# A change to a kernel

A Trainium2 kernel in raw Bass. Each change is traced through the code before it is run; then its result is given, and at the end why.

## The inputs

From the reference program:

~~~python
kernel_name = 'mk_decoder_preln_d2_seqx_r8_c795b5'
~~~

The reference program's inputs, by name, type and shape:

~~~text
x: float32 [4, 256, 256]
ctx_512: float32 [4, 512, 64]
L0_attn_q1_w: float32 [256, 256]
L0_attn_k1_w: float32 [256, 256]
L0_attn_q2_w: float32 [256, 256]
L0_attn_k2_w: float32 [256, 256]
L0_attn_v_w: float32 [256, 256]
L0_attn_o_w: float32 [256, 256]
L0_attn_lambda_param: float32 [16]
L0_xattn_Wq: float32 [2048, 256]
L0_xattn_w_kc_q: float32 [16, 128, 192]
L0_xattn_w_kc_kv: float32 [16, 128, 64]
L0_xattn_W_qr: float32 [16, 192, 64]
L0_xattn_W_kr: float32 [16, 64, 64]
L0_xattn_Wo: float32 [256, 2048]
L0_ffn_gate_weight: float32 [64, 256]
L0_ffn_inv_mapping: int32 [8, 8]
L0_ffn_mask_up_W: float32 [8, 256, 8]
L0_ffn_gate_W: float32 [8, 176, 256]
L0_ffn_gate_qa: float32 [8, 8, 8, 256]
L0_ffn_gate_qb: float32 [8, 8, 176, 8]
L0_ffn_gate_scale: float32 [8, 176]
L0_ffn_up_W: float32 [8, 176, 256]
L0_ffn_up_qa: float32 [8, 8, 8, 256]
L0_ffn_up_qb: float32 [8, 8, 176, 8]
L0_ffn_up_scale: float32 [8, 176]
L0_ffn_down_W: float32 [8, 256, 176]
L0_ffn_down_qa: float32 [8, 8, 8, 176]
L0_ffn_down_qb: float32 [8, 8, 256, 8]
L0_ffn_down_scale: float32 [8, 256]
L0_ffn_sh_gate_W: float32 [352, 256]
L0_ffn_sh_up_W: float32 [352, 256]
L0_ffn_sh_down_W: float32 [256, 352]
L1_attn_W_in: float32 [1024, 256]
L1_attn_conv_w: float32 [512, 1, 4]
L1_attn_conv_b: float32 [512]
L1_attn_W_out: float32 [256, 512]
L1_attn_W_mlp1: float32 [1024, 256]
L1_attn_W_mlp2: float32 [256, 1024]
L1_xattn_Wq: float32 [2048, 256]
L1_xattn_w_kc_q: float32 [16, 128, 192]
L1_xattn_w_kc_kv: float32 [16, 128, 64]
L1_xattn_W_qr: float32 [16, 192, 64]
L1_xattn_W_kr: float32 [16, 64, 64]
L1_xattn_Wo: float32 [256, 2048]
L1_ffn_w_gate: float32 [704, 256]
L1_ffn_w_up: float32 [704, 256]
L1_ffn_w_down: float32 [256, 704]
L1_ffn_up_reorder_index: int32 [256]
L1_ffn_down_reorder_index: int32 [704]
~~~

## The kernel

This version passes the check below. Parts that the changes do not touch are left out, as marked.

~~~python
from contextlib import ExitStack
import concourse.bass as bass
from concourse import mybir
P = 128
NB, S, D = 4, 256, 256
T = NB * S
TB = S // P
NT = T // P
KD = D // P
H = 16
HD = D // H
LC = 512
LT = LC // P
DC, DCQ, R, KH = 64, 192, 64, 128
# ... lines 15 to 18 left out
FI = 704
FC = (FI + P - 1) // P
FH = FI // 2
# ... lines 22 to 69 left out
def schedule():
    ev = []
    add = lambda *e: ev.append(e)
    n = NB * H
    def folds(layer, c, part):
        if part == 0:
            add("fold_n", layer, c)
        elif part == 1 and layer == 0:
            add("fold_l", c)
        elif part == 2 and layer == 0:
            add("fold_z", c)
        elif part in (1, 2):
            add("fold_y", c, part - 1)
        elif part == 3:
            add("fold_u", layer, c)
    add("norm", "A", 0)
    add("scale", "A", 0)
# ... lines 87 to 89 left out
    for i in range(n + 6):
        b, at = divmod(i, H)
# ... lines 92 to 99 left out
        if 1 <= i <= n:
            add("a_inverse", i - 1)
            add("a_scale", i - 1)
# ... lines 103 to 107 left out
        if i >= 21 and (i - 21) % H == 0:
            add("scale", "B", (i - 21) // H)
        if b + 1 < NB:
            if at == 2:
                add("norm", "A", b + 1)
            elif at == 3:
                add("scale", "A", b + 1)
            elif at == 5:
                add("xt", "A", b + 1)
            elif at == 10:
# ... lines 118 to 122 left out
        if i < NB:
            add("rope", i)
# ... lines 125 to 127 left out
    def at(unit, *events):
        forward.setdefault(unit, []).extend(events)
    def quantised(units, b):
        for k, e in zip(units, [("f_quant", b, part) for part in range(4)] + [("f_xt", b), ("f_sel", b)]):
            at(k, e)
    def tile(m, base, gates, ups, rest):
        for x in range(2):
            at(base + gates[x], ("f_g", m, x))
            at(base + ups[x], ("f_u", m, x))
        names = ("f_silu", "f_product", "f_scale", "f_rescale", "f_exponent", "f_sum", "f_round", "f_t", "f_y", "f_add")
# ... lines 138 to 148 left out
    tile(5, 63, *paired, (1,))
    last = NB - 1
    at(62, ("f_quant", last, 0, 0))
    at(63, ("f_quant", last, 1, 0))
    at(64, ("f_quant", last, 2, 0), ("f_quant", last, 3, 0))
# ... lines 154 to 167 stand in the diff
        if L == 0:
            add("xt", "B", 0)
            add("kv_turn", L, 0)
            for p in range(ahead):
                add("x_q", *divmod(p, H // 2))
        for i in range(n + 8):
            if i % H == 4 and i // H + 1 < NB:
                add("xt", "BE"[L], i // H + 1)
            if i < n:
                add("x_scores", L, i)
            if 3 <= i < n + 3:
                add("x_turn", L, i - 3, 0)
                add("x_turn", L, i - 3, 1)
            if i < n:
                add("x_exp", L, i)
            if 1 <= i <= n:
                add("x_norm", L, i - 1)
            if i >= 6 and i % 2 == 0 and i - 6 < (n, n - H)[L]:
                add("x_heads", L, (i - 6) // 2)
            if L == 1 and n - H <= i - 4 < n:
                add("x_heads", L, *placed(L, i - 4))
            p = i // 2 + ahead
            b, g = divmod(p, H // 2)
            if L == 0 and i % 2 == 1 and p < n // 2:
                add("x_q", b, g)
            if L == 1 and i % 2 == 1 and p <= n // 2:
# ... lines 194 to 196 left out
            if L == 1 and i % 2 == 0 and ahead < p <= n // 2:
                add("r_g", *divmod(p - 1, H // 2), 1)
            whole = (NB, NB - 1)[L]
            if i >= 21 and (i - 21) % H == 0 and (i - 21) // H < whole:
                add("x_out", L, (i - 21) // H, 0)
# ... lines 202 to 215 stand in the diff
                for e in gating((i - 22) // H).get((i - 22) % H, ()):
                    add(*e)
            if L == 1:
                for e in forward.pop(i, ()):
                    add(*e)
# ... lines 221 to 224 left out
    last = [e for es in gating(NB - 1).values() for e in es]
    shared = [("m_sg", 0), ("m_su", 0), ("m_sg", 1), ("m_su", 1), ("m_sy", 0), ("m_sg", 2), ("m_su", 2), ("m_sy", 1),
              ("m_sg", 3), ("m_su", 3), ("m_sy", 2), ("m_sy", 3)]
    after = {1: last[0:1], 2: last[1:2], 3: last[2:4], 5: last[4:5], 6: last[5:7], 9: last[7:8]}
# ... lines 229 to 233 left out
    both = lambda kind, b: [("norm", kind, b), ("scale", kind, b)]
    inner = {30: both("D", 0) + both("G", 0), 31: [("xt", "G", 0), ("d_x", 0)],
             32: [("d_conv", 0, 0), ("d_z", 0), ("norm", "D", 1), ("d_conv", 0, 1), ("scale", "D", 1),
                  ("norm", "G", 1), ("d_conv", 0, 2), ("scale", "G", 1)],
             33: [("xt", "G", 1), ("d_x", 1), ("d_conv", 0, 3), ("d_silu", 0)],
             34: [("d_gate", 0), ("d_conv", 1, 0), ("d_z", 1), ("norm", "D", 2), ("d_conv", 1, 1), ("scale", "D", 2),
                  ("norm", "G", 2), ("d_conv", 1, 2), ("scale", "G", 2)],
             35: [("d_out", 0), ("xt", "G", 2), ("d_x", 2), ("norm", "H", 0), ("d_conv", 1, 3), ("scale", "H", 0),
                  ("d_silu", 1)],
             36: [("d_z", 2), ("norm", "D", 3), ("d_conv", 2, 0), ("scale", "D", 3), ("norm", "G", 3),
                  ("d_conv", 2, 1), ("scale", "G", 3), ("d_gate", 1)]}
    prepare = {i: [] for i in range(len(m) + 5)}
    prepare[0].append(("w_start",))
    prepare[0].append(("w_table",))
    prepare[1].append(("w_count",))
    for what, first in ((0, 0), (1, 2), (2, 4), (3, 11)):
        for c in range(FC):
            prepare[first + c // 3].append(("w_fetch", what, c))
    rest = [("w_dmax",), ("w_dall",)] + [("w_quant", 2, p) for p in range(4)]
    for k, e in enumerate(rest):
        prepare[5 + k].append(e)
    for a in range(2):
        rest = [("w_quant", a, p) for p in range(6)] + [("w_turn", a), ("w_gather", a, 0), ("w_gather", a, 1),
# ... lines 257 to 277 left out
    rest = [("xt", "H", 0), ("d_m1", 0, 0), ("d_m1", 0, 1),
            ("d_out", 1), ("norm", "H", 1), ("d_conv", 2, 2), ("scale", "H", 1), ("d_conv", 2, 3),
            ("xt", "G", 3), ("d_x", 3), ("d_silu", 2), ("d_m2", 0), ("norm", "E", 0), ("d_conv", 3, 0), ("scale", "E", 0),
            ("d_z", 3), ("d_conv", 3, 1), ("d_gate", 2), ("d_conv", 3, 2),
            ("xt", "H", 1), ("d_m1", 1, 0), ("d_conv", 3, 3), ("d_silu", 3), ("d_m1", 1, 1),
            ("d_out", 2), ("norm", "H", 2), ("scale", "H", 2), ("fold", 0, 0), ("fold", 0, 1), ("d_gate", 3),
            ("d_m2", 1), ("norm", "E", 1), ("scale", "E", 1), ("xt", "H", 2), ("d_m1", 2, 0), ("d_m1", 2, 1),
            ("d_out", 3), ("norm", "H", 3), ("scale", "H", 3), ("fold", 0, 2), ("xt", "E", 0), ("kv_turn", 1, 0),
            ("fold", 0, 3), ("d_m2", 2), ("norm", "E", 2), ("r_g", 0, 0, 0), ("scale", "E", 2), ("fold", 1, 0),
# ... lines 287 to 289 left out
            ("scale", "E", 3), ("fold", 2, 1), ("r_g", 0, 3, 1), ("fold", 2, 2), ("fold", 2, 3),
# ... lines 291 to 320 left out
def decoder(nc, d, out):
# ... lines 322 to 325 left out
    last, attention = [{}, {}], True
# ... lines 327 to 343 left out
    norm_no = {e[1:]: n for n, e in enumerate(e for e in steps if e[0] == "norm")}
# ... lines 345 to 347 left out
    with ExitStack() as ctx:
        def sb(name, shape, dt=F32):
            return ctx.enter_context(nc.sbuf_tensor(name, shape, dt))
        def sem(name):
            return ctx.enter_context(nc.semaphore(name))
        X = sb("X", [P, NT, D])
        XN = sb("XN", [P, NT, D])
# ... lines 355 to 357 left out
        stats = sb("stats", [P, 2, TB, 6])
        mv = sb("mv", [P, 2, TB, 2])
        rstd = sb("rstd", [P, 2, 2, TB])
# ... lines 361 to 365 left out
        def halfwords(e, *dims):
            tensor, start = area(slot_of[e])
            return carve_as(psum[tensor], start, BF16, *dims)
# ... lines 369 to 402 left out
        L = carve(fold, 5632, 4, DC)
# ... lines 404 to 426 left out
        w_mask = sb("w_mask", [P, D])[:, :]
# ... lines 428 to 437 left out
        f_X = carve(flat_staged, o, 2, TB, D); o += 1024
# ... lines 439 to 444 left out
        f_TQ = carve_as(flat_staged, o, BF16, 2, FI); o += FI
        f_TT = carve_as(flat_staged, o, BF16, 2, FC, P); o += FC * P
        f_Y = carve(flat_staged, o, 2, D); o += 512
        f_T = [carve(work, at, FI) for at in (16896, 17600, 18304)]
        f_E = [carve(work, at, FI) for at in (19008, 19712, 14848)]
        f_s = sb("f_s", [P, 2, 3, NT])
# ... lines 451 to 465 left out
        m_E = carve(work, o, NT, NX); o += 512
        m_sc = carve(work, o, NT, NX + 2); o += 528
        m_rep = carve(work, o, NT, NX + 2); o += 528
        m_wd = carve(work, o, NT, NX); o += 512
        o = 16896
        m_wdT = carve(work, o, T, rows=NX); o += 1024
        m_flat = carve(work, o, NT, NX); o += 512
        m_val = carve(work, o, NT, NX); o += 512
        m_ex = carve(work, o, NT, NX); o += 512
        m_w = carve(work, o, NT, NX); o += 512
        m_t8 = carve(work, o, NT, 8); o += 64
        m_mx = carve(work, o, NT, NE); o += 64
        m_sum = carve(work, o, NT, NE); o += 64
        m_rsum = carve(work, o, NT, NE); o += 64
        m_nm = carve(work, o, NT); o += 8
        m_rs = carve(work, o, NT); o += 8
        m_r = carve(work, o, NT); o += 8
# ... lines 483 to 489 left out
        m_scal = carve(work, o, NT, NE); o += 64
# ... lines 491 to 512 left out
        norm_stats = sem("norm_stats")
        norm_rstd = sem("norm_rstd")
        normed = sem("normed")
# ... lines 516 to 536 left out
        w_quantised = sem("w_quantised")
        f_xq_ready = sem("f_xq_ready")
        f_silu = sem("f_silu")
        f_product = sem("f_product")
        f_inverse = sem("f_inverse")
        f_scaled = sem("f_scaled")
# ... lines 543 to 549 stand in the diff
        expert_loaded = [sem(f"expert_loaded{f}") for f in range(NE)]
        expert_scaled = sem("expert_scaled")
        m_sel_ready = sem("m_sel_ready")
        m_max_ready = sem("m_max_ready")
        m_wd_ready = sem("m_wd_ready")
# ... lines 555 to 564 left out
        def full(eng, e):
            eng.wait_ge(slot_full[slot_of[e]], use_of[e] + 1)
        def free(ins, e):
            ins.then_inc(slot_free[slot_of[e]], 1)
        def taken(eng, e):
            eng.wait_ge(slot_free[slot_of[e]], use_of[e] + 1)
# ... lines 571 to 587 left out
        def _(sp):
            sp.dma_start(X[:, 0:TB, :], d["x"][0].rearrange("(t p) d -> p t d", p=P)).then_inc(x_loaded[0], 16)
# ... lines 590 to 592 left out
            sp.dma_start(X[:, TB:2 * TB, :], d["x"][1].rearrange("(t p) d -> p t d", p=P)).then_inc(x_loaded[1], 16)
# ... lines 594 to 597 left out
            for b in range(2, NB):
                sp.dma_start(X[:, TB * b:TB * b + TB, :], d["x"][b].rearrange("(t p) d -> p t d", p=P))\
# ... lines 600 to 640 left out
                    sp.dma_start(r_cos, d["r_cos"]).then_inc(r_tables, 16)
                    sp.dma_start(r_sin, d["r_sin"]).then_inc(r_tables, 16)
            for b in range(NB - 1):
                sp.wait_ge(x_done, TB * (b + 1))
                sp.dma_start(out[b].rearrange("(t p) d -> p t d", p=P), X[:, TB * b:TB * b + TB, :])\
# ... lines 646 to 652 stand in the diff
        def _(pool):
            pool.memset(neg_half[:, :], -0.5).then_inc(half_set, 1)
            pool.memset(a_V, 0.0).then_inc(a_v_zeroed, 1)
            pool.wait_ge(half_set, 1)
            steps_done = [0]
            def norm(e):
                _, kind, b, *t = e
                n = norm_no[e[1:]]
                ts = slice(t[0], t[0] + 1) if t else slice(0, TB)
                pool.wait_ge(norm_stats, n + 1)
                if kind in "GH":
                    ins = pool.tensor_scalar(rstd[:, n % 2, 0, :], mv[:, n % 2, :, 1], 1e-24, 1.0 / D,
                                             ALU.max, ALU.mult)
                else:
                    ins = pool.tensor_scalar(rstd[:, n % 2, 0, ts], mv[:, n % 2, ts, 1], EPS, None, ALU.add)
# ... lines 668 to 670 left out
                pool.tensor_tensor(rstd[:, n % 2, 1, ts], rstd[:, n % 2, 0, ts], neg_half[:, ts], ALU.pow)\
                    .then_inc(norm_rstd, 1)
            def rope(e):
# ... lines 674 to 692 left out
            def w_start(e):
                full(pool, ("m_wt", NB - 1))
                for a in range(2):
                    pool.memset(w_W[:, a, FC - 1, :], 0.0).then_inc(w_zeroed, 1)
            def w_fetch(e):
                _, what, c = e
                n = min(P, FI - c * P)
# ... lines 700 to 704 left out
                elif what == 1:
# ... lines 706 to 709 left out
                else:
                    a, name = ((0, "f_gate"), (1, "f_up"))[what - 2]
                    pool.wait_ge(w_chained, 16 * FC)
                    if what == 3 and c == 0:
                        pool.wait_ge(w_quantised, 1)
                        pool.memset(w_W[:, 0, FC - 1, :], 0.0).then_inc(w_zeroed, 1)
# ... lines 716 to 719 left out
            def w_dall(e):
                pool.wait_ge(w_dmax_ready, 1)
                pool.partition_all_reduce(w_drow, w_tmp[:, 0, :], P, RMAX).then_inc(w_dall_ready, 1)
            def f_product_(e):
                n = e[1]
                if n >= TB * (NB - 1):
                    return
                for x in range(2):
                    taken(pool, ("f_u", n, x))
                pool.wait_ge(f_silu, n + 1)
# ... lines 730 to 741 stand in the diff
                i = e[1]
                pool.wait_ge(a_inverted, i + 1)
                if i >= 4:
                    full(pool, ("a_turn", i - 4))
# ... lines 746 to 752 stand in the diff
                if e[0] in tail:
                    tail[e[0]](e)
                if e[0] == "d_gate":
                    b = e[1]
                    pool.wait_ge(d_silu_ready, b + 1)
# ... lines 758 to 768 left out
        def _(act):
# ... lines 770 to 772 left out
            def xt(e):
                b = e[2]
                full(act, e)
                free(act.activation(XT[:, :, b * S:(b + 1) * S], view(e, KD, S), ACT.Copy), e)
            def a_q(e):
# ... lines 778 to 780 left out
                for m in range(2):
                    ins = act.activation(a_QM[:, e[1] % 2, m, :], view(e, S), ACT.Copy, scale=qmask[:, m:m + 1])
                free(ins, e)
            def a_v(e):
# ... lines 785 to 787 left out
                for t in range(TB):
                    dst = a_V[:, b % 2, t, :].rearrange("p (h c) -> p h c", c=32)[:, :, 0:HD]
                    src = view(e, TB, H, HD)[:, t]
                    ins = act.activation(dst, src, ACT.Copy)
# ... lines 792 to 803 left out
            def a_turn(e):
                p, t = divmod(e[1], 2)
                full(act, e)
                free(act.activation(a_AT[:, 2 * p % 8:2 * p % 8 + 2, :, t * P:(t + 1) * P], view(e, 2, TB, P),
                                    ACT.Copy), e)
            def copy_to(dst, *dims, **kw):
                def f(e):
                    full(act, e)
                    free(act.activation(dst(e), view(e, *dims, **kw), ACT.Copy), e)
                return f
            def kv_turn(e):
                _, lay, b = e
                full(act, e)
                for t in range(2):
                    for half in range(2):
                        ins = act.activation(kv_keys(b, half, t), kv_slot(e, t), ACT.Copy)
                free(ins, e)
            def x_q(e):
# ... lines 822 to 824 left out
                free(act.activation(x_Q[lay][(H // 2 * b + g) % PAIRS[lay]], view(e, S), ACT.Copy), e)
# ... lines 826 to 860 left out
            def m_wt(e):
                b = e[1]
                full(act, e)
                for half in range(2):
                    ins = act.activation(m_WT[NX * half:NX * half + NX, b * S:(b + 1) * S], view(e, S, rows=NX),
                                         ACT.Copy)
                free(ins, e)
            def m_wx(e):
# ... lines 869 to 872 left out
                free(act.activation(m_WX[:, f % 3, :], view(e, T), ACT.Copy), e)
# ... lines 874 to 882 left out
            def d_x(e):
# ... lines 884 to 890 left out
                free(act.activation(d_XP[:, b % 2, :, TAPS - 1:XPAD], view(e, DI // P, S), ACT.Copy), e)
# ... lines 892 to 907 left out
            def fold_n(e):
# ... lines 909 to 911 left out
                free(act.activation(N[0:rows, 4 * c:4 * c + 4], view(e, 4, 2, DC, rows=rows), ACT.Copy), e)
            def fold_y(e):
# ... lines 914 to 916 left out
                for h in range(2):
                    src = view(e, 2, 512)[:, h, 0:KD * DCQ].rearrange("p (k q) -> p k q", k=KD)
                    act.activation(Y[:, :, g, 2 * h, :], src[:, :, 0:P], ACT.Copy)
                    for x in range(2):
                        at = 64 * x + 32 * h
                        ins = act.activation(Y[:, :, g, 1, at:at + 32], src[:, :, P + 32 * x:P + 32 * x + 32],
                                             ACT.Copy)
                free(ins, e)
            def w_turn(e):
                full(act, e)
                src = halfwords(e, KD, FC * P)[:, :, 0:FI]
                free(act.activation(w_QT, src, ACT.Copy), e)
            def w_gather(e):
                _, a, k = e
                full(act, e)
                src = view(e, 2, 512)[:, :, 0:FH]
                free(act.activation(w_in[a][:, k, :].rearrange("p (a b) -> p a b", a=2), src, ACT.Copy), e)
            def f_xt(e):
                full(act, e)
                at = columns(e)
                src = halfwords(e, KD, S)[:, :, at]
                free(act.activation(f_XT[:, e[1] % 2, :, at], src, ACT.Copy), e)
            def f_sel(e):
                full(act, e)
                at = columns(e)
                free(act.activation(f_XS[:, e[1] % 2, :, at], view(e, KD, S)[:, :, at], ACT.Copy), e)
            def f_silu_(e):
                n = e[1]
                for x in range(2):
                    taken(act, ("f_g", n, x))
                if n >= 2:
                    act.wait_ge(f_product, n - 1)
# ... lines 949 to 954 stand in the diff
                _, lay, i = e
                if lay == 1:
                    act.wait_ge(x_inverted, i + 1)
                    for a in range(2):
                        ins = act.activation(x_P[:, i % 3, a, :], x_P[:, i % 3, a, :], ACT.Copy,
                                             scale=x_r[:, i % 4, a:a + 1])
                    ins.then_inc(x_norm_ready, 1)
            def f_t(e):
                n = e[1]
                full(act, e)
                src = halfwords(e, FC, P)
                act.activation(f_TT[:, n % 2, 0:FC - 1, :], src[:, 0:FC - 1, :], ACT.Copy)
                free(act.activation(f_TT[0:FI - (FC - 1) * P, n % 2, FC - 1, :],
                                    src[0:FI - (FC - 1) * P, FC - 1, :], ACT.Copy), e)
            todo = {"xt": xt, "a_q": a_q, "a_v": a_v, "a_exp": a_exp, "a_turn": a_turn,
                    "kv_turn": kv_turn, "x_q": x_q, "r_q": x_q,
                    "fold_n": fold_n,
                    "fold_l": copy_to(lambda e: L, 4, DC),
                    "fold_z": copy_to(lambda e: Z[:, :, 4 * DC * e[1]:4 * DC * (e[1] + 1)], KD, 4 * DC),
# ... lines 974 to 977 left out
                    "w_row": copy_to(lambda e: w_rows[e[1]], FI),
                    "f_xt": f_xt, "f_sel": f_sel,
                    "f_silu": f_silu_, "f_rescale": f_rescale, "f_t": f_t, "x_norm": x_norm,
# ... lines 981 to 983 left out
            for e in steps:
                if e[0] in todo:
                    todo[e[0]](e)
        @block.vector
        def _(dve):
            chain, tap = [0], {}
            def link(ins):
                chain[0] += 1
                ins.then_inc(dve_step, 1)
                dve.wait_ge(dve_step, chain[0])
            def norm(e):
                _, kind, b, *one = e
                n = norm_no[e[1:]]
                tiles = one or range(TB)
                if kind in "GH":
                    if kind == "G":
                        dve.wait_ge(normed, TB * (norm_no[("D", b)] + 1))
                    for t in range(TB):
                        src = XN[:, TB * b + t, :]
                        ins = dve.scalar_tensor_tensor(out=d_J, in0=src, scalar=1.0, in1=src, op0=ALU.mult,
                                                       op1=ALU.mult, accum_out=mv[:, n % 2, t, 1:2])
                        if t == TB - 1:
                            ins.then_inc(norm_stats, 1)
                        else:
                            link(ins)
                    return
                if kind == "A":
# ... lines 1011 to 1018 stand in the diff
                dve.wait_ge(norm_rstd, n + 1)
                if kind in "GH":
                    g = gh_no[(kind, b)]
                    if g >= 2:
                        full(dve, ("xt", *gh[g - 2]))
                    for t in range(TB):
                        dve.tensor_scalar(d_N[:, TB * (g % 2) + t, :], XN[:, TB * b + t, :],
                                          rstd[:, n % 2, 1, t:t + 1], None, ALU.mult).then_inc(normed, 1)
                    return
                for t in one or range(TB):
                    dve.tensor_scalar(XN[:, TB * b + t, :], X[:, TB * b + t, :], mv[:, n % 2, t, 0:1],
                                      rstd[:, n % 2, 1, t:t + 1], ALU.subtract, ALU.mult)\
                        .then_inc(normed, 1)
# ... lines 1032 to 1037 left out
            def x_out(e):
                _, lay, b, t = e
                full(dve, e)
                x = X[:, TB * b + t, :]
                free(dve.tensor_tensor(x, view(e, D), x, ALU.add), e)
                taken(dve, e)
            def a_scores(e):
                i = e[1]
                full(dve, e)
                dve.tensor_reduce(a_nm[:, i % 4, :], view(e, 4, S), AX.X, ALU.max, negate=True)\
# ... lines 1048 to 1067 left out
            def residual(e):
                b = e[-1]
                full(dve, e)
                xb = X[:, TB * b:TB * b + TB, :]
# ... lines 1072 to 1074 left out
            def x_scores(e):
                i = e[2]
                full(dve, e)
                dve.tensor_reduce(x_nm[:, i % 4, :], view(e, 2, LC), AX.X, ALU.max, negate=True)\
# ... lines 1079 to 1096 left out
            def m_gate(e):
                b = e[1]
                ts = slice(TB * b, TB * b + TB)
# ... lines 1100 to 1104 left out
                dve.tensor_reduce(m_nm[:, ts], view(e, TB, NX), AX.X, ALU.max, negate=True).then_inc(m_max_ready, 1)
            def m_top(e):
                _, b, t = e
                ts, n = slice(TB * b, TB * b + TB), TB * b + t
# ... lines 1109 to 1125 left out
            def m_flat_(e):
                b = e[1]
                ts = slice(TB * b, TB * b + TB)
# ... lines 1129 to 1137 left out
            def m_soft(e):
                b = e[1]
                ts = slice(TB * b, TB * b + TB)
# ... lines 1141 to 1258 left out
            def to_fp8(v, e, q):
                exponents(v, e)
                link(dve.tensor_tensor(v, v, e, ALU.add))
                return dve.tensor_tensor(q, v, e, ALU.subtract)
            def w_table(e):
# ... lines 1264 to 1275 left out
            def w_count(e):
                full(dve, e)
                free(dve.tensor_scalar(w_mask, view(e, D), 0.0, None, ALU.is_gt), e)
                taken(dve, e)
            def w_dmax(e):
                dve.wait_ge(w_fetched[2], 16 * FC)
                dve.wait_ge(w_zeroed, 2)
                dve.tensor_reduce(w_tmp[:, 0, :], w_W[:, 0].rearrange("p c o -> p o c"), AX.X, ALU.max,
                                  apply_absolute_value=True).then_inc(w_dmax_ready, 1)
            def w_scaled(a, part):
                w = w_W[:, 1 if a == 0 else 0]
                if a == 2:
# ... lines 1288 to 1290 left out
                    link(dve.tensor_tensor(w, w, w_tmp[:, 1:2, :].to_broadcast([P, FC, D]),
                                           ALU.mult))
                elif part == 0:
                    dve.wait_ge(w_fetched[a], 16 * FC)
                    if a == 1:
                        dve.wait_ge(w_zeroed, 3)
                    link(dve.tensor_tensor(w, w,
                                           w_mask.unsqueeze(1).to_broadcast([P, FC, D]), ALU.mult))
                elif part == 1:
                    link(dve.tensor_reduce(w_max[:, 0, :], w, AX.X, ALU.max, apply_absolute_value=True))
# ... lines 1301 to 1303 left out
                    link(over_range(w_max, 0, FC, w_max[:, 0, :]))
                else:
                    for c in range(FC):
                        link(dve.tensor_scalar(w[:, c, :], w[:, c, :], w_max[:, 2, c:c + 1], None,
                                               ALU.mult))
            def w_quant(e):
                _, a, part = e
                w = w_W[:, 1 if a == 0 else 0]
                first = 1 if a == 2 else 3
                if part < first:
                    w_scaled(a, part)
                elif part == first:
                    exponents(w, w_tmp)
                elif part == first + 1:
                    link(dve.tensor_tensor(w, w, w_tmp, ALU.add))
                else:
                    dve.tensor_tensor(w_down if a == 2 else w_Q, w, w_tmp, ALU.subtract)\
                        .then_inc(w_quantised, 1)
            def f_quant(e):
                _, b, part, *one = e
# ... lines 1324 to 1342 stand in the diff
                    if b >= 2 and tiles[0] == 0:
                        full(dve, ("f_xt", b - 2))
                    link(dve.tensor_tensor(v, v, x, ALU.add))
                    dve.tensor_tensor(f_XQ[:, b % 2, ts], v, x, ALU.subtract).then_inc(f_xq_ready, 1)
            def dequantise(e, a, dst):
# ... lines 1348 to 1350 left out
                free(dve.scalar_tensor_tensor(out=dst[:, at], in0=view(e, FH), scalar=f_s[:, 0, 1, n:n + 1],
                                              in1=w_rows[a][:, at], op0=ALU.mult, op1=ALU.mult), e)
            def f_g(e):
# ... lines 1354 to 1357 left out
                if n >= 2:
                    dve.wait_ge(f_silu, n - 1)
                dequantise(e, 0, f_G[:, n % 2, :])
            def f_u(e):
                dequantise(e, 1, f_T[e[1] % 3])
            def f_scale(e):
                n = e[1]
                dve.wait_ge(f_product, n + 1)
                link(dve.tensor_reduce(f_s[:, 1, 0, n:n + 1], f_T[n % 3], AX.X, ALU.max,
                                       apply_absolute_value=True))
                over_range(f_s[:, 1], n, 1, f_s[:, 1, 0, n:n + 1]).then_inc(f_inverse, 1)
            def f_product_(e):
                n = e[1]
                if n >= TB * (NB - 1):
                    for x in range(2):
                        taken(dve, ("f_u", n, x))
                    dve.wait_ge(f_silu, n + 1)
# ... lines 1375 to 1383 stand in the diff
                link(dve.tensor_scalar(f_E[n % 3].bitcast(I32), f_T[n % 3].bitcast(I32), EXPONENT, None,
# ... lines 1385 to 1396 stand in the diff
                if n >= 2:
# ... lines 1398 to 1404 stand in the diff
                    "m_a2": m_a2, "m_y": m_y, "m_sy": residual,
                    "norm": norm, "scale": scale, "a_k": a_k, "a_heads": a_heads, "a_scores": a_scores, "a_inverse": a_inverse, "a_mix": a_mix,
                    "a_out": residual,
                    "x_scores": x_scores, "x_norm": x_norm, "x_heads": x_heads, "x_out": x_out}
            for e in steps:
                if e[0] in todo:
                    todo[e[0]](e)
        @block.tensor
        def _(pe):
# ... lines 1414 to 1417 left out
            def xt(e):
                _, kind, b = e
                if xt_no[(kind, b)] == 0:
                    pe.wait_ge(ident_loaded, 16)
                pe.wait_ge(normed, TB * (norm_no[(kind, b)] + 1))
                o = view(e, KD, TB, P)
                for t in range(TB):
                    for k in range(KD):
                        if kind in "GH":
                            src = d_N[:, TB * (gh_no[kind, b] % 2) + t, k * P:(k + 1) * P]
                        else:
                            src = XN[:, TB * b + t, k * P:(k + 1) * P]
                        ins = pe.transpose(o[:, k, t, :], src, ident[:, :])
# ... lines 1431 to 1433 left out
            def a_in(w):
                def f(e):
# ... lines 1436 to 1439 left out
                    elif g == 0:
# ... lines 1441 to 1632 left out
            def part(f, at, *dims, **kw):
# ... lines 1634 to 1750 left out
            def w_count(e):
                pe.wait_ge(w_tables, 1)
                return group(view(e, D), [(ones16, w_hit[:, k, :]) for k in range(KD)])
            def w_turn(e):
                a = e[1]
                pe.wait_ge(w_quantised, a + 2)
                o = halfwords(e, KD, FC * P)
                for c in range(FC):
                    n = min(P, FI - c * P)
# ... lines 1760 to 1770 left out
            def w_row(e):
                for c in range(FC):
                    n = min(P, FI - c * P)
                    ins = pe.matmul(view(e, FI)[:, c * P:c * P + n], w_max[0:n, 1, c:c + 1].to_broadcast([n, P]),
                                    ident[0:n, 0:n], start=True, stop=True)
                return ins
            def f_xt(e):
                _, b, *one = e
                pe.wait_ge(f_xq_ready, b + 1 + (one[0] if one else 0))
                o = halfwords(e, KD, S)
                for t in one or range(TB):
# ... lines 1782 to 1785 left out
            def f_sel(e):
                b = e[1]
                taken(pe, ("f_xt", *e[1:]))
# ... lines 1789 to 1793 left out
            def hidden(e):
                name, n, x = e
                a = 0 if name == "f_g" else 1
                b, t = divmod(n, TB)
                taken(pe, ("f_sel", b, t) if b == NB - 1 else ("f_sel", b))
                taken(pe, ("w_gather", a, 1))
                return group(view(e, FH), [(f_XS[:, b % 2, k, t * P:(t + 1) * P], w_in[a][:, k, x * FH:(x + 1) * FH])
# ... lines 1801 to 1807 stand in the diff
                    ins = pe.transpose(o[0:m, c, :], f_TQ[:, n % 2, c * P:c * P + m], ident16)
                return ins
            def f_y(e):
                n = e[1]
                taken(pe, ("f_t", n))
                pairs = []
                for c in range(FC):
                    m = min(P, FI - c * P)
                    pairs.append((f_TT[0:m, n % 2, c, :], w_down[0:m, c, :]))
                return group(view(e, D), pairs)
            todo = {"w_count": w_count, "w_turn": w_turn, "w_gather": w_gather, "w_row": w_row, "f_xt": f_xt,
                    "f_sel": f_sel, "f_g": hidden, "f_u": hidden, "f_t": f_t, "f_y": f_y,
                    "d_x": d_x, "d_z": wide_in(d_win, lambda e: 4), "d_out": d_out, "d_m1": d_m1, "d_m2": d_m2,
# ... lines 1821 to 1828 left out
            for e in steps:
                if e[0] in PE_STEPS:
# ... lines 1831 to 1835 left out
                    todo[e[0]](e).then_inc(slot_full[s], 1)
def host_layout(i):
# ... lines 1838 to 1857 left out
    def rope(length, dim):
# ... lines 1859 to 1864 left out
    cos, sin = rope(LC, DC)
    a["k_cos"], a["k_sin"] = (w.reshape(LT, P, DC).transpose(1, 0, 2) for w in (cos, sin))
    cos, sin = rope(S, DCQ)
# ... lines 1868 to 1872 left out
    for lay in range(2):
        w = {n: f(f"L{lay}_xattn_{n}") for n in ("Wq", "w_kc_q", "w_kc_kv", "W_qr", "W_kr", "Wo")}
# ... lines 1875 to 1888 left out
        for c in range(4):
            h = slice(4 * c, 4 * c + 4)
            for at, v in ((CQR, qr), (CKR, kr), (CKC, kc), (CWQ, wq), (CKV, kvw), (CWO, wo)):
                part = v[:, h].reshape(v.shape[0], -1)
                chunks[4 * lay + c, :part.shape[0], at:at + part.shape[1]] = part
# ... lines 1894 to 1976 left out
~~~

## The check

Each version is built for the chip and then run in the instruction-level simulator with its race detector on. The run must end, and the outputs must be finite and agree with the reference within bounds. A version can fail by a data race, a semaphore race, a deadlock, NaN or inf, wrong values, a read of memory that it has not written, or a refusal by the build. The simulator fills memory that was never written with NaN and refuses most reads of bytes that still belong to an earlier tile.

## Change 1, to the kernel above

~~~diff
--- before.py
+++ after.py
@@ -154,14 +154,13 @@
     at(65, ("f_product", 5), ("f_scale", 4), ("f_rescale", 4), ("f_xt", last, 0))
     at(66, ("f_exponent", 4), ("f_sum", 4), ("f_sel", last, 0), ("f_scale", 5), ("f_rescale", 5))
     at(67, ("f_g", 6, 0), ("f_u", 6, 0), ("f_round", 4), ("f_t", 4), ("f_exponent", 5), ("f_sum", 5), ("f_g", 6, 1),
-       ("f_u", 6, 1), ("f_silu", 6))
-    at(68, ("f_y", 4), ("f_round", 5), ("f_t", 5), ("f_product", 6), ("f_add", 4))
-    at(69, *[("f_quant", last, part, 1) for part in range(4)], ("f_xt", last, 1), ("f_y", 5), ("f_scale", 6),
-       ("f_rescale", 6), ("f_add", 5))
-    at(70, ("f_sel", last, 1), ("f_exponent", 6), ("f_sum", 6))
-    at(71, ("f_g", 7, 0), ("f_g", 7, 1), ("f_u", 7, 0), ("f_u", 7, 1), ("f_round", 6), ("f_silu", 7), ("f_t", 6),
-       ("f_product", 7), ("f_scale", 7), ("f_y", 6), ("f_rescale", 7), ("f_exponent", 7), ("f_sum", 7), ("f_round", 7),
-       ("f_add", 6), ("f_t", 7), ("f_y", 7), ("f_add", 7))
+       ("f_silu", 6), ("f_u", 6, 1), ("f_y", 4), ("f_round", 5), ("f_product", 6))
+    at(68, ("f_add", 4), ("f_quant", last, 0, 1), ("f_t", 5), ("f_quant", last, 1, 1), ("f_quant", last, 2, 1),
+       ("f_quant", last, 3, 1), ("f_y", 5), ("f_xt", last, 1), ("f_scale", 6), ("f_rescale", 6), ("f_sel", last, 1),
+       ("f_exponent", 6), ("f_sum", 6), ("f_round", 6), ("f_add", 5))
+    at(69, ("f_g", 7, 0), ("f_g", 7, 1), ("f_silu", 7), ("f_u", 7, 0), ("f_u", 7, 1), ("f_t", 6), ("f_product", 7),
+       ("f_scale", 7), ("f_rescale", 7), ("f_exponent", 7), ("f_sum", 7), ("f_round", 7), ("f_y", 6), ("f_add", 6),
+       ("f_t", 7), ("f_y", 7), ("f_add", 7))
     def latent(L):
         nxt = "CF"[L]
         ahead = AHEAD[L]
@@ -202,14 +201,12 @@
             if i >= 22 and (i - 22) % H == 0 and (i - 22) // H < whole:
                 add("x_out", L, (i - 22) // H, 1)
                 add("norm", nxt, (i - 22) // H)
-            if i >= 23 and (i - 23) % H == 0 and (i - 23) // H < whole:
+            if L == 0 and i >= 23 and (i - 23) % H == 0 and (i - 23) // H < whole:
                 add("scale", nxt, (i - 23) // H)
             for t in range(TB):
                 if L == 1 and i == n - H + 12 + 8 * t:
                     add("x_out", L, NB - 1, t)
                     add("norm", nxt, NB - 1, t)
-                if L == 1 and i == n - H + 13 + 8 * t:
-                    add("scale", nxt, NB - 1, t)
             if i < n and i % H == 3 and i // H + 1 < NB:
                 add("kv_turn", L, i // H + 1)
             if L == 0 and i >= 23 and (i - 22) // H < NB - 1:
@@ -543,7 +540,9 @@
         f_exponents = sem("f_exponents")
         f_summed = sem("f_summed")
         f_rounded = sem("f_rounded")
+        last_rounded = sem("last_rounded")
         x_done = sem("x_done")
+        last_done = sem("last_done")
         r_ready = sem("r_ready")
         m_loaded = sem("m_loaded")
         m_inv_loaded = sem("m_inv_loaded")
@@ -646,7 +645,7 @@
                     .then_inc(out_stored, 16)
             for t in range(TB):
                 m = TB * (NB - 1) + t
-                sp.wait_ge(x_done, m + 1)
+                sp.wait_ge(last_done, t + 1)
                 sp.dma_start(out[NB - 1, t * P:(t + 1) * P, :], X[:, m, :]).then_inc(out_stored, 16)
             sp.wait_ge(out_stored, 16 * (NB + 1))
         @block.gpsimd
@@ -730,12 +729,20 @@
                 pool.tensor_tensor(f_T[n % 3], f_T[n % 3], f_SG[:, n % 2, :], ALU.mult).then_inc(f_product, 1)
             def f_sum(e):
                 n = e[1]
-                if n >= TB * (NB - 1):
+                if n == NT - 1:
                     return
                 pool.wait_ge(f_exponents, n + 1)
                 pool.tensor_tensor(f_T[n % 3], f_T[n % 3], f_E[n % 3], ALU.add).then_inc(f_summed, 1)
+            def f_round(e):
+                n = e[1]
+                if n == NT - 2:
+                    pool.wait_ge(f_summed, n + 1)
+                    full(pool, ("f_t", n - 2))
+                    pool.tensor_tensor(f_TQ[:, n % 2, :], f_T[n % 3], f_E[n % 3], ALU.subtract).then_inc(f_rounded, 1)
             def f_add(e):
                 n = e[1]
+                if n >= TB * (NB - 1):
+                    return
                 taken(pool, ("f_y", n))
                 pool.tensor_tensor(X[:, n, :], X[:, n, :], f_Y[:, n % 2, :], ALU.add).then_inc(x_done, 1)
             def a_scale(e):
@@ -746,7 +753,7 @@
                 pool.tensor_tensor(a_A[:, i % 4], a_P[:, i % 3, :, 0, :],
                                    by_map(a_r, i)[:, :, 0].unsqueeze(2).to_broadcast([P, 2, S]), ALU.mult)\
                     .then_inc(a_scaled, 1)
-            tail = {"rope": rope, "a_scale": a_scale, "w_start": w_start, "w_fetch": w_fetch, "w_dall": w_dall, "f_product": f_product_, "f_sum": f_sum, "f_add": f_add}
+            tail = {"rope": rope, "a_scale": a_scale, "w_start": w_start, "w_fetch": w_fetch, "w_dall": w_dall, "f_product": f_product_, "f_sum": f_sum, "f_round": f_round, "f_add": f_add}
             for e in steps:
                 if e[0] == "norm":
                     norm(e)
@@ -949,6 +956,8 @@
                 act.activation(f_SG[:, n % 2, :], f_G[:, n % 2, :], ACT.Silu).then_inc(f_silu, 1)
             def f_rescale(e):
                 n = e[1]
+                if n >= TB * (NB - 1):
+                    return
                 act.wait_ge(f_inverse, n + 1)
                 act.activation(f_T[n % 3], f_T[n % 3], ACT.Copy, scale=f_s[:, 1, 2, n:n + 1]).then_inc(f_scaled, 1)
             def x_norm(e):
@@ -1011,8 +1020,13 @@
                     dve.wait_ge(x_loaded[b], 16)
                 for t in tiles:
                     link(dve.bn_stats(stats[:, n % 2, t, :], X[:, TB * b + t, :]))
-                    dve.bn_aggr(mv[:, n % 2, t, :], stats[:, n % 2, t, :]).then_inc(norm_stats, 1) \
-                        if t == tiles[-1] else link(dve.bn_aggr(mv[:, n % 2, t, :], stats[:, n % 2, t, :]))
+                    if kind == "F" and t == tiles[-1]:
+                        dve.bn_aggr(mv[:, n % 2, t, :], stats[:, n % 2, t, :]).then_inc(norm_stats, 1)
+                        dve.wait_ge(norm_stats, n + 1)
+                    elif t == tiles[-1]:
+                        dve.bn_aggr(mv[:, n % 2, t, :], stats[:, n % 2, t, :]).then_inc(norm_stats, 1)
+                    else:
+                        link(dve.bn_aggr(mv[:, n % 2, t, :], stats[:, n % 2, t, :]))
             def scale(e):
                 _, kind, b, *one = e
                 n = norm_no[e[1:]]
@@ -1324,19 +1338,21 @@
                 tiles = one or range(TB)
                 ts, ns = slice(tiles[0], tiles[-1] + 1), slice(TB * b + tiles[0], TB * b + tiles[-1] + 1)
                 v, x = f_X[:, b % 2, ts], f_Xt[:, ts]
+                n = norm_no[("F", b, *one)]
                 if part == 0:
-                    if one:
-                        dve.wait_ge(normed, TB * norm_no[("F", b, 0)] + one[0] + 1)
-                    else:
-                        dve.wait_ge(normed, TB * (norm_no[("F", b)] + 1))
-                    link(dve.tensor_tensor(v, XN[:, ns, :], w_mask.unsqueeze(1).to_broadcast([P, len(tiles), D]),
-                                           ALU.mult))
+                    for t in tiles:
+                        link(dve.scalar_tensor_tensor(out=f_X[:, b % 2, t], in0=X[:, TB * b + t, :],
+                                                      scalar=mv[:, n % 2, t, 0:1], in1=w_mask, op0=ALU.subtract,
+                                                      op1=ALU.mult))
                     link(dve.tensor_reduce(f_s[:, 0, 0, ns], v, AX.X, ALU.max, apply_absolute_value=True))
                 elif part == 1:
+                    dve.wait_ge(norm_rstd, n + 1)
+                    link(dve.tensor_tensor(f_s[:, 0, 0, ns], f_s[:, 0, 0, ns], rstd[:, n % 2, 1, ts], ALU.mult))
                     link(over_range(f_s[:, 0], ns.start, len(tiles), f_s[:, 0, 0, ns]))
                     for t in tiles:
                         at = f_X[:, b % 2, t]
-                        link(dve.tensor_scalar(at, at, f_s[:, 0, 2, TB * b + t:TB * b + t + 1], None, ALU.mult))
+                        link(dve.tensor_scalar(at, at, rstd[:, n % 2, 1, t:t + 1],
+                                               f_s[:, 0, 2, TB * b + t:TB * b + t + 1], ALU.mult, ALU.mult))
                 elif part == 2:
                     exponents(v, x)
                 else:
@@ -1375,9 +1391,15 @@
                     dve.tensor_tensor(f_T[n % 3], f_T[n % 3], f_SG[:, n % 2, :], ALU.mult).then_inc(f_product, 1)
             def f_sum(e):
                 n = e[1]
+                if n == NT - 1:
+                    dve.wait_ge(f_exponents, n + 1)
+                    link(dve.tensor_tensor(f_T[n % 3], f_T[n % 3], f_E[n % 3], ALU.add))
+            def f_rescale(e):
+                n = e[1]
                 if n >= TB * (NB - 1):
-                    dve.wait_ge(f_exponents, n + 1)
-                    dve.tensor_tensor(f_T[n % 3], f_T[n % 3], f_E[n % 3], ALU.add).then_inc(f_summed, 1)
+                    dve.wait_ge(f_inverse, n + 1)
+                    dve.tensor_scalar(f_T[n % 3], f_T[n % 3], f_s[:, 1, 2, n:n + 1], None, ALU.mult)\
+                        .then_inc(f_scaled, 1)
             def f_exponent(e):
                 n = e[1]
                 dve.wait_ge(f_scaled, n + 1)
@@ -1385,12 +1407,21 @@
                                        ALU.bitwise_and))
                 dve.tensor_scalar(f_E[n % 3], f_E[n % 3], FP8_NORMAL, FP8_ROUND, ALU.max, ALU.mult)\
                     .then_inc(f_exponents, 1)
+            def f_add(e):
+                n = e[1]
+                if n >= TB * (NB - 1):
+                    taken(dve, ("f_y", n))
+                    dve.tensor_tensor(X[:, n, :], X[:, n, :], f_Y[:, n % 2, :], ALU.add).then_inc(last_done, 1)
             def f_round(e):
                 n = e[1]
-                dve.wait_ge(f_summed, n + 1)
+                if n == NT - 2:
+                    return
+                if n < NT - 1:
+                    dve.wait_ge(f_summed, n + 1)
                 if n >= 2:
                     full(dve, ("f_t", n - 2))
-                dve.tensor_tensor(f_TQ[:, n % 2, :], f_T[n % 3], f_E[n % 3], ALU.subtract).then_inc(f_rounded, 1)
+                dve.tensor_tensor(f_TQ[:, n % 2, :], f_T[n % 3], f_E[n % 3], ALU.subtract)\
+                    .then_inc(f_rounded if n < NT - 1 else last_rounded, 1)
             def f_y(e):
                 n = e[1]
                 full(dve, e)
@@ -1398,7 +1429,7 @@
                     dve.wait_ge(x_done, n - 1)
                 free(dve.scalar_tensor_tensor(out=f_Y[:, n % 2, :], in0=view(e, D), scalar=f_s[:, 1, 1, n:n + 1],
                                               in1=w_drow, op0=ALU.mult, op1=ALU.mult), e)
-            todo = {"f_product": f_product_, "f_sum": f_sum, "w_table": w_table, "w_count": w_count, "w_dmax": w_dmax, "w_quant": w_quant, "f_quant": f_quant, "f_g": f_g,
+            todo = {"f_product": f_product_, "f_sum": f_sum, "f_rescale": f_rescale, "f_add": f_add, "w_table": w_table, "w_count": w_count, "w_dmax": w_dmax, "w_quant": w_quant, "f_quant": f_quant, "f_g": f_g,
                     "f_u": f_u, "f_scale": f_scale, "f_exponent": f_exponent, "f_round": f_round, "f_y": f_y,
                     "d_x": d_x, "d_conv": d_conv_, "d_out": d_out, "d_m2": d_m2, "r_g": r_g,
                     "m_gate": m_gate, "m_top": m_top, "m_flat": m_flat_, "m_soft": m_soft, "m_su": m_su, "m_xe": m_xe, "m_a": m_a, "m_gated": m_gated,
@@ -1801,7 +1832,10 @@
                                            for k in range(KD)])
             def f_t(e):
                 n = e[1]
-                pe.wait_ge(f_rounded, n + 1)
+                if n < NT - 1:
+                    pe.wait_ge(f_rounded, n + 1)
+                else:
+                    pe.wait_ge(last_rounded, 1)
                 o = halfwords(e, FC, P)
                 for c in range(FC):
                     m = min(P, FI - c * P)
~~~

### Trace

1. Hunks in order.
- Schedule, units 67 to 71: tiles 4 to 7 are reordered and units 70 and 71 are gone.
- `latent`: no `scale` event for kind "F".
- New semaphores `last_rounded` and `last_done`. SP stores tiles 6 and 7 on `last_done`.
- Pool: `f_sum` now covers n=6, `f_round` is new for n=6, `f_add` is only for n<6.
- ACT: `f_rescale` only for n<6.
- DVE: norm "F" waits for its own `norm_stats`. `f_quant` reads X, mv and rstd instead of XN. `f_sum` is for n=7, `f_rescale` and `f_add` for n>=6, and `f_round` skips 6.
- PE: `f_t` 7 waits on `last_rounded`.

2. Constants: NT=8, TB=2, NB=4, n=64. The last norms fall at i=60 (tile 6) and i=68 (tile 7), from `i == n - H + 12 + 8 * t`. Inside unit 68, `x_out` and `norm` are added before `forward.pop(i)`, so `("f_quant", last, 0, 1)`, now at 68, follows its norm. Unit 69 is below n+8=72, so it is popped.

3. Does dropping the F scales starve `normed`? PE waits `TB * (norm_no[(kind, b)] + 1)`. The E norms and scales sit in the list before `latent(1)`, and its only norms are "F". The removed increments therefore come after every count a printed `xt` needs. The old F waits on `normed` are removed too, and `f_quant` was the only printed F reader of XN.

4. Is mv written before the new scalar read? `bn_aggr ... then_inc(norm_stats, 1)` is followed by `dve.wait_ge(norm_stats, n + 1)`. The increments come only from DVE, in norm order, so the `[P,1]` scalar is not stale; the Trainium skill's VectorE page warns of exactly that stale read when no wait stands between. For a two-tile norm, tile 0 goes through `link`. rstd is guarded by `dve.wait_ge(norm_rstd, n + 1)` in part 1.

5. Do mv and rstd, two slots by n % 2, survive until part 1? Norm F2 and norm F(3,1) share a slot. F(3,1) is at 68, while block 2's quantising must precede tile 5's gates at about 63. F(3,0) is at 60 with quant parts 0 and 1 at 62 and 63, and its slot is not reused. F1 shares with F(3,0) at 60, and F0 with F2 at 54. The units for blocks 0 and 1 are in left-out lines, so nothing is concluded against them. Part 1's rstd reads are linked, so a later norm's `norm_stats` increment follows them.

6. Arithmetic and shapes. Before: ((X-mean)*rstd)*mask. Now: (X-mean)*mask, then times rstd, then times the inverse. A 0/1 mask commutes exactly, and multiplying the maximum by a positive rstd is monotone, so the maximum is the same. `f_s[:, 0, 0, ns]` and `rstd[:, n % 2, 1, ts]` are both [P, len]; for tile 7, ns is 7:8 and ts is 1:2. The two pointer scalars are both fp32. The key `("F", 3, 1)` matches `e[1:]` of the norm event. Each in-place write is linked.

7. `f_rescale` on DVE for n=6. It waits `f_inverse` >= 7 and increments `f_scaled`, which ACT raised to 6. Can DVE's increment stand in for ACT's sixth? `f_exponent` 5 (unit 67) waits `f_scaled` >= 6 on DVE before rescale 6 (unit 68) is issued. The increments are ordered.

8. `f_product` mixes Pool (0 to 5) and DVE (6, 7). `f_scale` 5 at unit 66 waits for 6 on DVE before product 6 at 67. Product 6 needs `f_silu` >= 7; silu 6 needs `f_product` >= 5 and the f_g 6 slots, all earlier in the list.

9. `f_rounded` mixes DVE (0 to 5) with Pool (6). Can Pool's increment satisfy PE's `f_t` 5 wait for 6? Pool's own `full(pool, ("f_t", 4))` proves only round 4. But Pool sum 6 needs `f_exponents` >= 7, and DVE issues exponent 6 after its `f_y` 5 in unit 68, which does `full(dve, e)`. PE's `f_y` 5 follows `taken(pe, ("f_t", 5))`, and so follows the `f_t` 5 wait. Pool's increment is strictly later. Round 7 would have been unordered with round 6, and it uses `last_rounded` instead.

10. `f_summed`: Pool alone now increments it, 0 to 6. DVE waits at most 6 (round 5), and Pool waits 7 for its own sum. Sum 7 goes through `link`, so round 7 needs no `f_summed`.

11. Buffers. f_TQ[0] for round 6 was read by `f_t` 4: `full` closes it. f_TQ[1] for round 7: `full(dve, ("f_t", 5))`. Tile 6 uses f_T[0] and f_E[0]; tile 7 uses index 1, so nothing overwrites Pool's operands. f_T[1] and f_E[1] were last read at n=4 by Pool sum 4, which round 4 waited for, and by DVE round 4. For f_TT[0], ACT's `f_t` 6 copy waits for PE's `f_t` 6, behind `f_y` 4 on PE; matmuls complete in program order. f_TT[1] likewise has `f_y` 5 in unit 68 ahead of `f_t` 7. Pool's operands are all SBUF, which is legal.

12. `x_done` reaches 6 from Pool. SP waits for 2, 4 and 6. `f_y` 6 waits 5 and `f_y` 7 waits 6, satisfied by adds 4 and 5, which protects f_Y. DVE `f_add` waits `taken(dve, ("f_y", n))`, which the f_Y write itself increments. `last_done` rises in DVE order, 1 for tile 6 and 2 for tile 7, matching SP's `t + 1`. X reads by `f_quant` are linked before those writes.

13. Deadlock walk, 67 to 69. Pool: sum 5, norm(3,1), add 4, sum 6, round 6, add 5. DVE: round 5, product 6, norm, quant 0 to 3, with `f_y` 5 between part 3 and scale 6, then exponent 6. PE: t5, y5, xt, sel, g7, u7, t6, y6, t7, y7. ACT: silu 6, t5, xt, sel, silu 7, t6, t7. `f_t` 6 waits for 7, met by Pool at 68; round 7 precedes `f_y` 6 on DVE and needs only `f_t` 5. Every wait points backwards in the list. Slot assignment and the semaphore total are in left-out lines; two more semaphores are a small growth.

14. Forecast: no printed line yields a fault. The riskiest access is Pool's shared increment of `f_rounded`, closed by DVE's `full(dve, e)` in `f_y` 5 ahead of exponent 6. Next is the mv/rstd slot lifetime, whose early blocks rest on unprinted units. The version should pass.

Verdict before the run: it passes the check (chance of passing: 83 in 100).

### Result

The version passed the check. It also gave the right result on a Trainium2 chip.

## Why change 1 passed

A near version failed with a semaphore race:

~~~text
SemaphoreRace: DVE (I-6784) increments semaphore 172:f_summed from 7 to 8 and is not ordered after Pool (I-793)'s wait for it >= 7, which can be met by Pool (I-791) (incremented it to 7) and also by this update: on hardware the wait may pass after either.
~~~

From that version to this one (the hunks that bear on the fault; 4 others are left out):

~~~diff
--- before.py
+++ after.py
@@ -1397,5 +1394,5 @@
                 if n == NT - 1:
                     dve.wait_ge(f_exponents, n + 1)
-                    dve.tensor_tensor(f_T[n % 3], f_T[n % 3], f_E[n % 3], ALU.add).then_inc(f_summed, 1)
+                    link(dve.tensor_tensor(f_T[n % 3], f_T[n % 3], f_E[n % 3], ALU.add))
             def f_rescale(e):
                 n = e[1]
@@ -1420,16 +1417,10 @@
                 if n == NT - 2:
                     return
-                dve.wait_ge(f_summed, n + 1)
+                if n < NT - 1:
+                    dve.wait_ge(f_summed, n + 1)
                 if n >= 2:
                     full(dve, ("f_t", n - 2))
-                dve.tensor_tensor(f_TQ[:, n % 2, :], f_T[n % 3], f_E[n % 3], ALU.subtract).then_inc(f_rounded, 1)
-            def f_t(e):
-                n = e[1]
-                if n == NT - 1:
-                    full(dve, e)
-                    src, dst = halfwords(e, FC, P), f_TT[:, n % 2]
-                    m = FI - (FC - 1) * P
-                    dve.tensor_copy(dst[:, FC - 2, :], src[:, FC - 2, :]).then_inc(f_copied, 1)
-                    dve.tensor_copy(dst[0:m, FC - 1, :], src[0:m, FC - 1, :]).then_inc(f_copied, 1)
+                dve.tensor_tensor(f_TQ[:, n % 2, :], f_T[n % 3], f_E[n % 3], ALU.subtract)\
+                    .then_inc(f_rounded if n < NT - 1 else last_rounded, 1)
             def f_y(e):
                 n = e[1]
@@ -1842,5 +1833,8 @@
             def f_t(e):
                 n = e[1]
-                pe.wait_ge(f_rounded, n + 1)
+                if n < NT - 1:
+                    pe.wait_ge(f_rounded, n + 1)
+                else:
+                    pe.wait_ge(last_rounded, 1)
                 o = halfwords(e, FC, P)
                 for c in range(FC):
~~~

The easiest place to break is a counter that two engines raise. In the near version Pool summed tile 6, raised `f_summed` to 7 and waited for 7 in `f_round`. DVE summed tile 7 after waiting only for `f_exponents`, and raised the same semaphore to 8. Nothing ordered that increment after Pool's sum or wait, and the message names this pair: DVE "from 7 to 8" against "Pool (I-793)'s wait for it >= 7". The rule comes from the message: a wait must not be open to an unordered second increment.

Here sum 7 is `link(dve.tensor_tensor(...))`, which raises `dve_step` and waits on it. Round 7 skips `f_summed` through `if n < NT - 1`, so Pool alone raises it.

`f_rounded` had the same shape: Pool raises it for tile 6, and DVE would raise it for tile 7. Round 7 now raises `last_rounded`, and PE waits for that at 1. That the old form would race too is likely, not run on its own.

The change of engine from DVE's round 5 to Pool's round 6 stays ordered. DVE's `full(dve, e)` in `f_y` 5 comes before exponent 6. Pool's sum 6 waits for exponent 6, and PE passed its `f_t` 5 wait before `f_y` 5.

The trace in hindsight. The forecast was right. Steps 9 and 10 decided it: Pool alone raises `f_summed`, DVE waits for at most 6 and Pool for 7, and round 7 has its own semaphore. The recount agrees: the last norms at units 60 and 68, `f_scaled` at 6 before DVE's first increment, `x_done` ending at 6 and `last_done` at 2. Step 5 left the quantising units of blocks 0 and 1 open, and step 13 left slot assignment and the semaphore total open, all in left-out lines. The passing check settles these for this build, and the separate chip run also gave the right result.

To carry over. When one tile's work moves to another engine, list for each semaphore it raises every engine that increments it and every wait. Then show, for each wait that a cross-engine increment could help meet without being counted by it, that the increment is ordered after that wait or after the increments the wait counts, or give it its own semaphore.
